# A change to a kernel

A Trainium2 kernel in raw Bass. Each change is traced through the code before it is run; then its result is given, and at the end why.

## The inputs

From the reference program:

~~~python
kernel_name = 'mk_lm_tower_d1_tok_ids768_r4_d7879d'
~~~

The reference program's inputs, by name, type and shape:

~~~text
x: int32 [8, 256]
L0_tok_emb_table: float32 [50257, 64]
L0_tok_spos0: float32 [3, 64]
L0_tok_spos1: float32 [3, 64]
L0_attn_gamma_in: float32 [192]
L0_attn_beta_in: float32 [192]
L0_attn_W_in: float32 [192, 768]
L0_attn_conv_w: float32 [384, 3]
L0_attn_conv_b: float32 [384]
L0_attn_x_proj_w: float32 [2, 384, 44]
L0_attn_dt_w: float32 [2, 12, 384]
L0_attn_dt_b: float32 [2, 384]
L0_attn_A_log: float32 [2, 384, 16]
L0_attn_D_skip: float32 [2, 384]
L0_attn_merge_w: float32 [2]
L0_attn_gamma_out: float32 [384]
L0_attn_beta_out: float32 [384]
L0_attn_W_out: float32 [384, 192]
L0_ffn_router_w: float32 [8, 192]
L0_ffn_probe_w: float32 [24, 192]
L0_ffn_router_emb: float32 [8, 24]
L0_ffn_fatigue: float32 [8]
L0_ffn_energy: float32 [8]
L0_ffn_w_fast1: float32 [8, 192, 768]
L0_ffn_w_slow1: float32 [8, 192, 768]
L0_ffn_h_fast1: float32 [8, 192, 768]
L0_ffn_m_gate1: float32 [8]
L0_ffn_b1: float32 [8, 768]
L0_ffn_w_fast2: float32 [8, 768, 192]
L0_ffn_w_slow2: float32 [8, 768, 192]
L0_ffn_h_fast2: float32 [8, 768, 192]
L0_ffn_m_gate2: float32 [8]
L0_ffn_b2: float32 [8, 192]
~~~

## The kernel

This version passes the check below. Parts that the changes do not touch are left out, as marked.

~~~python
import concourse.bass as bass
from concourse import mybir
from contextlib import ExitStack
FP32 = mybir.dt.float32
BF16 = mybir.dt.bfloat16
I32 = mybir.dt.int32
U32 = mybir.dt.uint32
ALU = mybir.AluOpType
ACT = mybir.ActivationFunctionType
AX = mybir.AxisListType
P = 128
BATCH, SEQ = 8, 256
TOK = BATCH * SEQ
TILES = TOK // P
SUB = 64
NPOS = 3
C = 192
KT, KC = 2, C // 2
DI = 384
DB = DI // P
NS = 16
RANK = 12
GT = 512
NG = TOK // GT
TG = GT // P
SG = GT // SEQ
PAIR = 2
UG = 2 * (NS // PAIR)
NU = NG * UG
IG = UG * DB
ITEMS = NG * IG
E, H = 8, 768
EACH = NU // E
HB = H // P
SEL = 2 * NPOS
STATES, C_BUFS = 4, 3
SP = 3
DR = 24
RC = E + DR + 1 + E
EPS = 1e-5
CH_CONV, CH_CB, CH_DTB, CH_ALOG, CH_D = 0, 3, 4, 6, 38
CH = 40
SHIFT = P.bit_length() - 1
TOP = 2
SLOTS = (TOP * TOK - E) // P + E
AHEAD = 7
HH = H // 2
HP = P // 2
WB = H + HH
WC = WB + HB
GATE_W = DB * GT
SKEW, LINE = 6, 16
DTU_AT = 37856
class Steps:
    def __init__(self, eng, sem, base=0):
        self.eng, self.sem, self.base, self.n = eng, sem, base, 0
    def __call__(self, ins):
        ins.then_inc(self.sem, 1)
        self.n += 1
    def wait(self):
        self.eng.wait_ge(self.sem, self.base + self.n)
    def then(self, ins):
        self(ins)
        self.wait()
def build(nc, tok, emb, spos, pos, chan, w_in, gb_in, xproj, dt_w, gb_out, w_out, merge, w_route, emb_t,
          energy, fatigue, gates12, b1, b2, wf1, ws1, hf1, wf2, ws2, hf2, gates_dram, b_rows, x_rows, y_rows, out):
    ctx = ExitStack()
    with ctx:
        def sb(name, shape, dt=FP32):
            return ctx.enter_context(nc.sbuf_tensor(name, shape, dt))
        def sem(name):
            return ctx.enter_context(nc.semaphore(name))
# ... lines 73 to 91 left out
        zeros = sb("zeros", [P, PAIR, SG])
        ones = sb("ones", [P, P])
        iota_e = sb("iota_e", [P, E])
        iota_i = sb("iota_i", [P, E], I32)
        iota_p = sb("iota_p", [P, P])
        iota_pi = sb("iota_pi", [P, P], I32)
        before = sb("before", [P, P])
# ... lines 99 to 123 left out
        ARENA = 44032
# ... lines 125 to 197 left out
        HOT_B, HOT_A = TOP * TILES * P // 2, TOP * TILES * SLOTS
        PART = TOP * TILES // 4
# ... lines 200 to 202 left out
        w1_at = used[0]
        w1 = cut([E, WC])
        used[0] = w1_at + E * KT * H
        w2_at = used[0]
        w2 = cut([E, HB, C])
        slot_x_t = [cut([2, P]) for _ in range(2)]
        x_cur = [cut([2 * P]) for _ in range(2)]
        w1_cur = [cut([WC]), ln_flat[:, KT * H:KT * H + WC]]
        routed = cut([TILES, RC])
        w_out_sb = cut([DB, C])
        rt = {n: cut([TILES, E]) for n in ("a", "b", "logit", "top", "hot0", "hot1", "gate", "f")}
        rt_i = cut([TILES, E], U32)
        rt_sq = cut([TILES, DR])
        tables = used[0]
        rt_1 = {n: sb("rt1_" + n, [P, TILES]) for n in ("n2", "n", "m", "r", "tp", "d", "e", "s", "g0", "g1")}
        w2_flat = w2.rearrange("p a b c -> p (a b c)")
        w1_all = w1.rearrange("p e a -> p (e a)")
        def y_back(g):
            return w2_flat[:, TG * TOP * C * g:TG * TOP * C * (g + 1)].rearrange("p (t c) -> p t c", t=TG)
        LATE, YT = E // 2, 3
        FREE_W1 = (3, 6, 7)
        gate_back = [dt_all[0][0], dt_all[1][0], dt_all[2][0], dt_all[0][1]]
        used[0] = w2_at + LATE * HB * C
        y_t = [cut([DB, GT]) for _ in range(YT)]
        assert used[0] <= w2_at + E * HB * C
        x_g_t = [ln_flat[0:KC, KT * GT * i:KT * GT * (i + 1)].rearrange("p (k t) -> p k t", k=KT) for i in range(2)]
        h_t = [ln_flat[:, H * i:H * (i + 1)].rearrange("p (a b) -> p a b", b=P) for i in range(2)]
        H_BANKS = (0, 4)
        OUT_BANKS, XT_BANKS, R_BANKS = (3, 5), (0, 3), (2, 7)
        gate_t = ln_flat[0:E, 0:TOK]
        by_et = [ln_flat[:, TOK + E * TILES * i:TOK + E * TILES * (i + 1)] for i in range(8)]
        tot, run_tot, offs, not_first = (m.rearrange("p (e t) -> p e t", e=E) for m in by_et[0:4])
        full, hots, *picked = (m.rearrange("p (t e) -> p t e", e=E) for m in by_et[4:8])
        used[0] = tables
        B2_BANKS, B2_AT = (3, 4, 5, 6, 7, 0, 1, 2), P
        where_f, slot_f, place_f = (cut([TOP, TILES]) for _ in range(3))
        where_i, slot_i, place_i = (cut([TOP, TILES], I32) for _ in range(3))
        past = cut([SLOTS, E], parts=1)
        past_n = cut([SLOTS], parts=1)
        slot_expert = cut([SLOTS], I32, parts=1)
        cnt_i, cnt_s = (cut([E], I32) for _ in range(2))
        n_slots, end_slot, base_row = (cut([E]) for _ in range(3))
        held = cut([SLOTS])
        empty = cut([SLOTS])
        empty_s = cut([SLOTS])
        src_2 = cut([SLOTS], I32)
        src_row = cut([SLOTS], I32)
        dst_row = cut([SLOTS], I32)
        x_g = [cut([TG, C]) for _ in range(NG)]
        sum1 = nc.dram_tensor("summed_first", (E, C, H), FP32, kind="Internal").ap()
        sum2 = nc.dram_tensor("summed_second", (E, P, HB, C), FP32, kind="Internal").ap()
        ps = ctx.enter_context(nc.psum_tensor("ps", [P, 8, 512], FP32))
        Y, X_BANK, T_BANK = 0, 3, 7
        y_ps = ps[:, Y:Y + DB, :].rearrange("p a b -> p (a b)")
        s_tok = sem("tokens_loaded")
        s_front = sem("front_loaded")
        s_par = sem("params_loaded")
# ... lines 260 to 264 left out
        s_sel_t = sem("select_weights_t_ready")
        s_mix_ps = sem("mix_product")
        s_emb = sem("embedding_ready")
        s_ln_in = sem("layer_norm_variance_ready")
        s_rstd_in = sem("layer_norm_rstd_ready")
        s_ident = sem("ident_ready")
        s_setup_v = sem("setup_vector")
        v_step = sem("vector_step")
        a_step = sem("scalar_step")
# ... lines 274 to 314 left out
        s_yv = sem("y_left_banks")
        s_added = sem("layer_output_added")
        s_ln2 = sem("expert_norm_variance_ready")
        s_rstd2 = sem("expert_norm_rstd_ready")
# ... lines 319 to 344 left out
        s_counted = sem("counts_read")
        s_acc = sem("accumulator_started")
        s_slow = sem("slow_weights_staged")
        s_slow_w = sem("slow_weights_scaled")
# ... lines 349 to 386 left out
        WIN_LOADS, PAR_LOADS = 9, 25
        MIX_BANKS, SEL_BANK = (7, 5, 6, 7), 4
        DT_BANK = 2
        BY_ACT = (1, 3, 5)
        FIRST_BANKS = (0, 0, 0, 1, 0, 1, 0, 1)
        c_rows = b_rows
        def unit_of(u):
            g, r = divmod(u, UG)
            return g, r // 2, r % 2
        def alone(eng):
            eng.sem_inc(s_passed, 1)
        block = ctx.enter_context(nc.Block())
        @block.sync
        def _(sp):
            sp.dma_start(tok_sb[:], tok).then_inc(s_tok, 16)
            for i in range(2):
                sp.dma_start(pos_sb[:, 2 * i:2 * (i + 1), :], pos).then_inc(s_front, 16)
            sp.wait_ge(s_setup_v, 1)
            rest = P - KC
            loads = [(chan_sb[:], chan), (w_in_a[0:KC], w_in[:, 0, :]), (w_in_a[KC:P], w_in[0:rest, 1, :]),
# ... lines 407 to 424 left out
            for dst, src in loads[:WIN_LOADS]:
                sp.dma_start(dst, src, allow_slow_non_contiguous=True).then_inc(s_win, 16)
            for g in range(NG):
                sp.wait_ge(s_rows[g], 16 * TG)
            for dst, src in loads[WIN_LOADS:]:
                sp.dma_start(dst, src, allow_slow_non_contiguous=True).then_inc(s_par, 16)
            for g in range(NG):
                if g == 0:
# ... lines 433 to 436 left out
            for j in range(HB):
                sp.dma_start(b1_sb[:, :, j], b1[0, :, P * j:P * (j + 1)].rearrange("e p -> p e"), allow_slow_non_contiguous=True).then_inc(s_b1, 16)
            for g in range(NG):
                sp.wait_ge(s_lb, g + 1)
                for d in range(2):
                    sp.dma_start(c_rows[d, NS * g:NS * (g + 1), :], lb[g % 2][96 + NS * d:96 + NS * (d + 1), :]).then_inc(s_c_st[g % 2], 16)
            def load_c(u):
                g, pair, d = unit_of(u)
                first = NS * g + PAIR * pair
                sp.dma_start(c_bc[u % C_BUFS].rearrange("p n t -> p (n t)"),
                             c_rows[d, first:first + PAIR, :].rearrange("(o n) t -> o (n t)", o=1).to_broadcast([P, PAIR * GT])).then_inc(s_c_ld[u % C_BUFS], 16)
# ... lines 448 to 452 left out
            def stage_slow(e):
                if e:
                    sp.wait_ge(s_summed, 32 * e)
                sp.dma_start(stage1, ws1[e]).then_inc(s_slow, 16)
                sp.dma_start(stage2, ws2[e]).then_inc(s_slow, 16)
            def store_sum(e):
                sp.wait_ge(s_hebb, 32 * (e + 1))
                sp.dma_start(sum1[e].rearrange("(k p) h -> p k h", k=KT), stage1).then_inc(s_summed, 16)
                sp.dma_start(sum2[e], stage2).then_inc(s_summed, 16)
# ... lines 462 to 476 left out
            def load_first(e):
                sp.dma_start(w1[:, e, 0:H], sum1[e, 0:P, :]).then_inc(s_w_ld[e], 16)
                for i in range(2):
                    sp.dma_start(w1[HP * i:HP * (i + 1), e, H:WB], sum1[e, P:C, HH * i:HH * (i + 1)]).then_inc(s_w_ld[e], 16)
            def load_second(e):
                sp.dma_start(w2[:, e], sum2[e]).then_inc(s_w_ld[e], 16)
# ... lines 483 to 507 left out
        def _(pool):
# ... lines 509 to 532 left out
            def times_u(g, d):
                pool.wait_ge(s_dtu_ps, TG * (2 * g + d))
                g_.tensor_tensor(dtu, dt_all[g][d], u_all[g], ALU.mult).then_inc(s_dtu, 1)
            def add_weights(e, first, second, added):
                g_.dma_start(stage1, first[e], accum_op=ALU.add).then_inc(added, 16)
                g_.dma_start(stage2, second[e], accum_op=ALU.add).then_inc(added, 16)
            for i in range(ITEMS):
# ... lines 540 to 543 left out
                if blk == 0:
                    pool.wait_ge(s_c_ld[u % C_BUFS], 16 * (u // C_BUFS + 1))
                e, part = divmod(i - 3 * DB, EACH * DB)
                if part == 1 and 0 <= e < E:
                    pool.wait_ge(s_slow_w, e + 1)
                    add_weights(e, wf1, wf2, s_fast)
                if part == 2 * DB + 1 and 0 <= e < E:
                    pool.wait_ge(s_fast, 32 * (e + 1))
                    add_weights(e, hf1, hf2, s_hebb)
                pool.wait_ge(s_scan, i + 1)
                g_.tensor_tensor(state[i % STATES], state[i % STATES], c_bc[u % C_BUFS], ALU.mult).then_inc(s_mul, 1)
            def gather(s):
                g_.indirect_dma_start(out=slot_rows[:, s, :], out_offset=None, in_=x_rows,
                                      in_offset=bass.IndirectOffsetOnAxis(ap=src_row[:, s:s + 1].bitcast(U32), axis=0)).then_inc(s_gather, 16)
            def gathered(end, n):
                pool.wait_ge(s_gather, 16 * end)
                pool.sem_inc(s_slot_in, n)
            def scatter(s):
                g_.indirect_dma_start(out=y_rows, out_offset=bass.IndirectOffsetOnAxis(ap=dst_row[:, s:s + 1].bitcast(U32), axis=0),
                                      in_=slot_rows[:, s, :], in_offset=None).then_inc(s_scatter, 16)
# ... lines 564 to 581 left out
        def _(dve):
# ... lines 583 to 590 left out
            v.memset(zeros[:], 0.0)
            v.memset(ones[:], 1.0).then_inc(s_setup_v, 1)
            def moments(src, t0, n, m, done):
                for t in range(n):
                    st(v.bn_stats(stats[:, t0 + t, :], src(t)))
                st.wait()
                for t in range(n):
                    last = v.bn_aggr(m[:, t0 + t, :], stats[:, t0 + t, :])
                last.then_inc(done, 1)
            def newton(t0, n, m, root):
                var, r, a, b = m[:, t0:t0 + n, 1], root[:, t0:t0 + n], nt1[:, t0:t0 + n], nt2[:, t0:t0 + n]
                st.then(v.tensor_tensor(a, r, r, ALU.mult))
                st.then(v.scalar_tensor_tensor(b, var, EPS, a, ALU.add, ALU.mult))
                st.then(v.tensor_scalar(a, b, -0.5, 1.5, ALU.mult, ALU.add))
                st.then(v.tensor_tensor(r, r, a, ALU.mult))
            def of_group(g):
                return slice(TG * g, TG * (g + 1))
            def embedded(g, cols, src):
                return v.scalar_tensor_tensor(resid[:, of_group(g), cols], src, float(C) ** 0.5, pos_sb[:, :, cols], ALU.mult, ALU.add)
            def select_logits(g):
                dve.wait_ge(s_rows[g], 16 * TG)
                six = rows[:, of_group(g), 0:SEL].rearrange("p t (i k) -> p t i k", k=NPOS)
                st.then(v.tensor_reduce(sel_m[:, of_group(g)], six, AX.X, ALU.max))
                v.tensor_tensor(sel_d[:, of_group(g)], six, sel_m[:, of_group(g)].unsqueeze(3).to_broadcast([P, TG, 2, NPOS]), ALU.subtract).then_inc(s_sel_d, 1)
            def embed_rows(g):
                if g == 0:
                    dve.wait_ge(s_front, 32)
                st(embedded(g, slice(0, SUB), rows[:, of_group(g), :]))
            def select(g):
                dve.wait_ge(s_sel_e, g + 1)
                st.then(v.tensor_reduce(sel_s[:, of_group(g)], sel_e[:, of_group(g)], AX.X, ALU.add))
                st.then(v.reciprocal(sel_r[:, of_group(g)], sel_s[:, of_group(g)]))
                v.tensor_tensor(sel_w[:, of_group(g)], sel_e[:, of_group(g)], sel_r[:, of_group(g)].unsqueeze(3).to_broadcast([P, TG, 2, NPOS]), ALU.mult).then_inc(s_sel_w, 1)
            def embed_mix(g):
                dve.wait_ge(s_mix_ps, g + 1)
                embedded(g, slice(SUB, C), ps[:, MIX_BANKS[g], :].rearrange("p (t c) -> p t c", t=TG)).then_inc(s_emb, 1)
                dve.wait_ge(s_emb, g + 1)
                st.wait()
                moments(lambda t: resid[:, TG * g + t, :], TG * g, TG, mv, s_ln)
            def norm_first(g):
                group = of_group(g)
                dve.wait_ge(s_rstd, g + 1)
                newton(TG * g, TG, mv, rs)
                st.then(v.tensor_tensor(nt1[:, group], rs[:, group], rs[:, group], ALU.mult))
                v.tensor_tensor(mv2[:, group, 1], mv[:, group, 1], nt1[:, group], ALU.mult).then_inc(s_ln_in, 1)
            def norm_rows(g):
                for t in range(TG * g, TG * (g + 1)):
                    last = v.tensor_scalar(ln_in[:, t, :], resid[:, t, :], mv[:, t, 0:1], rs[:, t:t + 1], ALU.subtract, ALU.mult)
                last.then_inc(s_lnin, 1)
            def norm_second(g):
                dve.wait_ge(s_lnin, g + 1)
                dve.wait_ge(s_rstd_in, g + 1)
                newton(TG * g, TG, mv2, rs2)
                dve.sem_inc(s_rs2, 1)
# ... lines 645 to 659 left out
            def convolve(g):
                for blk in range(DB):
# ... lines 662 to 664 left out
                    cv = conv[g % 2][:, blk, :].rearrange("p (s t) -> p s t", t=SEQ)
                    bank = ps[:, 2 + blk, :]
                    xi = bank.rearrange("p (s t) -> p s t", t=SEQ)
                    st.then(v.tensor_scalar(conv[g % 2][:, blk, :], bank, chan_sb[:, blk, 1:2], chan_sb[:, blk, CH_CB:CH_CB + 1],
                                            ALU.mult, ALU.add))
                    st.then(v.scalar_tensor_tensor(cv[:, :, 1:SEQ], xi[:, :, 0:SEQ - 1], chan_sb[:, blk, 0:1],
# ... lines 671 to 708 left out
            def correction(n):
                w, e = sp_w[n % SP], sp_e[n % SP]
                dve.wait_ge(s_e, n + 1)
                if n in BY_ACT:
                    dve.wait_ge(s_w, BY_ACT.index(n) + 1)
                else:
                    st.then(v.tensor_scalar(w, e, 1.0, None, ALU.add))
                v.scalar_tensor_tensor(w, w, -1.0, e, ALU.add, ALU.subtract).then_inc(s_c, 1)
            def add_pos(n):
                g, d = divmod(n, 2)
                dt = dt_all[g][d]
                dve.wait_ge(s_l, n + 1)
                bank = ps[:, DT_BANK + DB * d:DT_BANK + DB * (d + 1), :].rearrange("p a b -> p (a b)")
                flat = dt.rearrange("p a b -> p (a b)")
                v.scalar_tensor_tensor(flat, bank, 0.0, flat, ALU.max, ALU.add).then_inc(s_pl, 1)
            def subtract_correction(n):
                g, d = divmod(n, 2)
                dt = dt_all[g][d]
                dve.wait_ge(s_pl, n + 1)
                dve.wait_ge(s_c, n + 1)
                v.tensor_tensor(dt, dt, sp_w[n % SP], ALU.subtract).then_inc(s_dt, 1)
            def times_u(d):
                v.tensor_tensor(dtu_b if d else dtu, dt_all[0][d], u_all[0], ALU.mult).then_inc(s_dtu, 1)
# ... lines 732 to 761 left out
            def keep_y(g):
                dve.wait_ge(s_sum, IG * (g + 1))
                v.tensor_copy(y_all[g].rearrange("p t c -> p (t c)"), y_ps).then_inc(s_yv, 1)
            def moments_y(g):
                dve.wait_ge(s_yv, g + 1)
                moments(lambda t: y_all[g][:, t, :], TG * g, TG, mv, s_ln_y)
            def keep_dtu_t(g, d, t):
                n = 8 * g + TG * d + t
                dve.wait_ge(s_dtu_ps, n + 1)
                v.tensor_copy(dtu_t[g % 2][d][:, t, :], ps[:, T_BANK, 0:DI]).then_inc(s_dtu_t, 1)
# ... lines 772 to 782 left out
            def norm_y(g):
                for t in range(TG):
                    i = TG * g + t
                    last = v.tensor_scalar(y_all[g][:, t, :], y_all[g][:, t, :], mv[:, i, 0:1], rs[:, i:i + 1], ALU.subtract, ALU.mult)
                last.then_inc(s_yn, 1)
            def gate_y(g):
                dve.wait_ge(s_gate_ld[g], 16)
                for blk in range(DB):
                    dve.wait_ge(s_yt, DB * g + blk + 1)
                    v.tensor_tensor(y_t[g % YT][:, blk, :], y_t[g % YT][:, blk, :], gate_back[g][:, blk, :], ALU.mult).then_inc(s_yg, 1)
            def add_layer(g):
                dve.wait_ge(s_o_ps, g + 1)
                part = resid[:, TG * g:TG * (g + 1), :]
                v.tensor_tensor(part.rearrange("p (a b) c -> p a (b c)", b=2), part.rearrange("p (a b) c -> p a (b c)", b=2),
                                ps[:, OUT_BANKS[g % 2]:OUT_BANKS[g % 2] + 2, 0:2 * C], ALU.add).then_inc(s_added, 1)
                dve.wait_ge(s_added, g + 1)
                moments(lambda t: resid[:, TG * g + t, :], TG * g, TG, mv2, s_ln2)
            def norm_x(g):
                dve.wait_ge(s_rstd2, g + 1)
                newton(TG * g, TG, mv2, rs2)
                for t in range(TG):
                    i = TG * g + t
                    last = v.tensor_scalar(x_g[g][:, t, :], resid[:, i, :], mv2[:, i, 0:1], rs2[:, i:i + 1], ALU.subtract, ALU.mult)
                last.then_inc(s_xg, 1)
# ... lines 807 to 844 left out
            def by_tile(m):
                return m[:].unsqueeze(2).to_broadcast([P, TILES, E])
            def by_expert(m):
                return m[:].unsqueeze(1).to_broadcast([P, TILES, E])
# ... lines 849 to 883 left out
            st.then(v.tensor_copy(n_slots, cnt_s))
            st.then(v.tensor_tensor_scan(end_slot, ones[:, 0:E], n_slots, 0.0, ALU.mult, ALU.add))
            st(v.tensor_tensor(past, iota_p[0:1, 0:SLOTS].unsqueeze(2).to_broadcast([1, SLOTS, E]),
                               end_slot[0:1, :].unsqueeze(1).to_broadcast([1, SLOTS, E]), ALU.is_ge))
# ... lines 888 to 897 left out
            for k in range(TOP):
                st(v.tensor_reduce(where_f[:, k, :], picked[k], AX.X, ALU.add))
            st.then(v.tensor_reduce(past_n, past, AX.X, ALU.add))
            st(v.tensor_scalar(slot_expert, past_n, float(E - 1), None, ALU.min))
            st.then(v.tensor_copy(where_i, where_f))
            st(v.tensor_scalar(slot_i, where_i, SHIFT, None, ALU.logical_shift_right))
            st.then(v.tensor_scalar(place_i, where_i, P - 1, None, ALU.bitwise_and))
            st(v.tensor_copy(slot_f, slot_i))
            st.then(v.tensor_copy(place_f, place_i))
            def each(m, n):
                return m.rearrange("p k t -> p (k t)").unsqueeze(2).to_broadcast([P, TOP * TILES, n])
            v.tensor_tensor(is_slot, iota_p[:, 0:SLOTS].unsqueeze(1).to_broadcast([P, TOP * TILES, SLOTS]), each(slot_f, SLOTS), ALU.is_equal).then_inc(s_is_slot, 1)
            dve.wait_ge(s_is_slot, 1)
            v.tensor_tensor(hot_a[:, :, 0, :], is_slot, each(row_hi[:], SLOTS), ALU.mult).then_inc(s_hot_a, 1)
            for part in range(4):
                turn = slice(PART * part, PART * (part + 1))
                v.tensor_tensor(hot_b[:, turn, :], iota_p[:].unsqueeze(1).to_broadcast([P, PART, P]), each(place_f, P)[:, turn, :],
                                ALU.is_equal).then_inc(s_place, 1)
            dve.wait_ge(s_held, 1)
            st.then(v.tensor_copy(empty_s, ps[:, 2, 0:SLOTS]))
            st.then(v.tensor_tensor(held, ps[:, 2, SLOTS:2 * SLOTS], empty_s, ALU.add))
            st(v.tensor_scalar(src_2, held, -1.0, 0.0, ALU.add, ALU.max))
            st.then(v.tensor_scalar(empty, held, 0.0, None, ALU.is_equal))
            v.tensor_scalar(src_row, src_2, 1, None, ALU.logical_shift_right).then_inc(s_src, 1)
            st.then(v.tensor_tensor(empty_s, empty, spare[:], ALU.mult))
            v.scalar_tensor_tensor(dst_row, held, -1.0, empty_s, ALU.add, ALU.add).then_inc(s_dst, 1)
            for first, bank, n in ((5, 0, 3), (0, 3, 5)):
                part = resid[:, 2 * first:2 * (first + n), :].rearrange("p (a b) c -> p a (b c)", b=2)
                last = v.tensor_tensor(part, part, ps[:, bank:bank + n, B2_AT:B2_AT + 2 * C], ALU.add)
            last.then_inc(s_acc, 1)
            def relu(s, half):
                dve.wait_ge(s_h_ps, s + 1)
                if not isinstance(s, int) or s >= 2:
                    dve.wait_ge(s_o2, s)
                bias = w1_cur[half][:, WB:WC]
                for i in range(2):
                    hid = h_t[half][:, 3 * i:3 * (i + 1), :]
                    added = v.tensor_tensor(hid, ps[:, H_BANKS[half] + i, 0:HH].rearrange("p (a b) -> p a b", b=P),
                                            bias[:, 3 * i:3 * (i + 1)].unsqueeze(2).to_broadcast([P, 3, P]), ALU.add)
                    if i == 0:
                        added.then_inc(s_hb, 1)
                        dve.wait_ge(s_hb, s + 1)
                    else:
                        added.then_inc(s_hr, 1)
                        dve.wait_ge(s_hr, s + 1)
                    v.scalar_tensor_tensor(hid, hid, 0.0, hid, ALU.max, ALU.mult).then_inc(s_h[i], 1)
            def keep(s):
                dve.wait_ge(s_o2, s + 2)
                row = slot_rows[:, bass.ds(s, 1), :].rearrange("p a c -> p (a c)") if not isinstance(s, int) else slot_rows[:, s, :]
                v.tensor_copy(row, ps[:, 3, 0:C]).then_inc(s_y, 1)
            dve.sem_inc(s_y, 1)
            relu(0, 0)
            with dve.Fori(0, (SLOTS - 1) // 2) as pair:
                for i in range(2):
                    relu(2 * pair + 1 + i, 1 - i)
                    keep(2 * pair + i)
            keep(SLOTS - 1)
            for g in range(NG):
                dve.wait_ge(s_back[g], 16)
                if g == 0:
                    dve.wait_ge(s_acc, 1)
                if g:
                    tiles = slice(TG * g, TG * (g + 1))
                    for t in range(TG):
                        i = g * TG + t
                        st(v.scalar_tensor_tensor(resid[:, i, :], y_back(g)[:, t, 0:C], rt_1["g0"][:, i:i + 1], resid[:, i, :], ALU.mult, ALU.add))
                    dve.wait_ge(s_scaled, g)
                    st.wait()
                    v.tensor_tensor(resid[:, tiles, :], resid[:, tiles, :], y_back(g)[:, :, C:2 * C], ALU.add).then_inc(s_final, 1)
                    continue
                for k in range(TOP):
                    for t in range(TG):
                        i = g * TG + t
                        last = v.scalar_tensor_tensor(resid[:, i, :], y_back(g)[:, t, C * k:C * k + C], rt_1[f"g{k}"][:, i:i + 1],
                                                      resid[:, i, :], ALU.mult, ALU.add)
                        if k == 0:
                            st(last)
                    if k == 0:
                        st.wait()
                last.then_inc(s_final, 1)
        @block.scalar
        def _(act):
            a = nc.scalar
            a.preload_act_table_set("natural_log_exp_and_others")
            st = Steps(act, a_step)
            def rstd(t0, n, m, root, ready, k, done):
                act.wait_ge(ready, k)
                st.then(a.activation(nt2[:, t0:t0 + n], m[:, t0:t0 + n, 1], ACT.Ln, bias=eps_sb[:]))
                a.activation(root[:, t0:t0 + n], nt2[:, t0:t0 + n], ACT.Exp, scale=-0.5).then_inc(done, 1)
            act.wait_ge(s_mix_z, 1)
            for t in range(TG):
                for i in range(2):
                    row = SEL * t + NPOS * i
                    act.dma_start(mix_w[row:row + NPOS, t, SUB * i:SUB * (i + 1)],
                                  spos[:, NPOS * SUB * i:NPOS * SUB * (i + 1)].rearrange("o (k c) -> (o k) c", k=NPOS)).then_inc(s_mix_w, 16)
            act.wait_ge(s_setup_v, 1)
            def select_exp(g):
                group = slice(TG * g, TG * (g + 1))
                act.wait_ge(s_sel_d, g + 1)
                a.activation(sel_e[:, group], sel_d[:, group], ACT.Exp).then_inc(s_sel_e, 1)
            def keep_sel_t(g):
                act.wait_ge(s_sel_ps, g + 1)
                if g >= 2:
                    act.wait_ge(s_mix_ps, g - 1)
                a.activation(sel_t[g % 2], ps[0:TG * SEL, SEL_BANK, P * g:P * (g + 1)], ACT.Copy).then_inc(s_sel_t, 1)
            def first_root(g):
                rstd(TG * g, TG, mv, rs, s_ln, g + 1, s_rstd)
            def second_root(g):
                rstd(TG * g, TG, mv2, rs2, s_ln_in, g + 1, s_rstd_in)
            def norm_in(g):
                act.wait_ge(s_rs2, g + 1)
                if g >= 2:
                    act.wait_ge(s_xn_ps, g - 1)
                for t in range(TG):
                    i = g * TG + t
                    st(a.activation(xn[g % 2][:, t, 0:C], ln_in[:, i, :], ACT.Copy, scale=rs2[:, i:i + 1]))
                st.wait()
                a.activation(xn[g % 2][:, :, C:2 * P], xn[g % 2][:, :, P:C], ACT.Copy).then_inc(s_xn, 1)
            def keep_xn_t(g):
                act.wait_ge(s_xn_ps, g + 1)
                if g >= 2:
                    act.wait_ge(s_z, DB * (g - 1))
                    act.wait_ge(s_xi, DB * (g - 1))
                for k in range(2):
                    a.activation(xn_t[g % 2][:, k, :], ps[:, k, :], ACT.Identity, scale=gb_in_sb[:, k, 0:1],
                                 bias=gb_in_sb[:, k, 1:2]).then_inc(s_xn_t, 1)
            def keep_z(g, blk, func):
                act.wait_ge(s_z, DB * g + blk + 1)
                a.activation(sz[g][:, blk, :], ps[:, 5 + blk, :], func).then_inc(s_sz, 1)
            def keep_u(g, blk):
                act.wait_ge(s_conv, DB * g + blk + 1)
                a.activation(u_all[g][:, blk, :], conv[g % 2][:, blk, :], ACT.Silu).then_inc(s_u, 1)
            def keep_lb(g):
                act.wait_ge(s_lb_ps, g + 1)
                if g >= 2:
                    act.wait_ge(s_c_st[g % 2], 32)
                a.activation(lb[g % 2], ps[:, 0, :], ACT.Identity, scale=row_scale[:], bias=row_one[:]).then_inc(s_lb, 1)
# ... lines 1035 to 1089 left out
            def keep_first_dtu_t(i):
                act.wait_ge(s_dtu_ps, i + 1)
                a.activation(dtu_t[0][i // TG][:, i % TG, :], ps[:, FIRST_BANKS[i], 0:DI], ACT.Copy).then_inc(s_dtu_t, 1)
            def keep_bt(g):
                act.wait_ge(s_bt_ps, g + 1)
                a.activation(bt[:, TG * g:TG * (g + 1), :], ps[:, 1, 0:TG * 2 * NS].rearrange("p (t n) -> p t n", t=TG), ACT.Copy).then_inc(s_bt, 1)
# ... lines 1096 to 1126 left out
            def scale_x(u):
                g, pair, d = unit_of(u)
                act.wait_ge(s_dtu_t, 8 * g + TG * (d + 1))
                if u >= 2:
                    act.wait_ge(s_x_ps, DB * (u - 1))
                for t in range(TG):
                    col = NS * d + PAIR * pair
                    a.activation(x_t[u % 2][:, t, :], dtu_t[g % 2][d][:, t, :], ACT.Copy, scale=bt[:, TG * g + t, col:col + 1])
                for t in range(TG):
                    col = NS * d + PAIR * pair + 1
                    last = a.activation(b_diag[u % 2][:, t, :], ident[:], ACT.Copy, scale=bt[:, TG * g + t, col:col + 1])
                last.then_inc(s_x_t, 1)
            def exps(u):
                g, pair, d = unit_of(u)
                lo, hi = (1, SEQ) if d == 0 else (0, SEQ - 1)
                for blk in range(DB):
                    if u >= 2:
                        act.wait_ge(s_scan, DB * (u - 2) + blk + 1)
                    out_a = decay[d][blk].rearrange("p n (s t) -> p n s t", t=SEQ)
                    src = dt_all[g][d][:, blk, :].rearrange("p (s t) -> p s t", t=SEQ)
                    for n in range(PAIR):
                        last = a.activation(out_a[:, n, :, lo:hi], src[:, :, lo:hi], ACT.Exp,
                                            scale=neg_a[:, blk, d, PAIR * pair + n:PAIR * pair + n + 1])
                    last.then_inc(s_decay, 1)
            def scale_slow(e):
                act.wait_ge(s_slow, 32 * (e + 1))
                for staged, parts, row in ((stage1, KC, 0), (stage2, P, 1)):
                    last = a.activation(staged, staged, ACT.Copy, scale=mg_sb[0:parts, row, e:e + 1])
                last.then_inc(s_slow_w, 1)
            def edges(d):
                for blk in range(DB):
                    edge = decay[d][blk].rearrange("p n (s t) -> p n s t", t=SEQ)[:, :, :, 0 if d == 0 else SEQ - 1]
                    last = a.activation(edge, zeros[:], ACT.Copy)
                last.then_inc(s_edge, 1)
# ... lines 1161 to 1189 left out
            def keep_y_t(g):
                act.wait_ge(s_yt_ps, g + 1)
                if g >= YT:
                    act.wait_ge(s_o_ps, g - YT + 1)
                for blk in range(DB):
                    a.activation(y_t[g % YT][:, blk, :], ps[:, blk, :], ACT.Identity, scale=gb_out_sb[:, 0, blk:blk + 1],
                                 bias=gb_out_sb[:, 1, blk:blk + 1]).then_inc(s_yt, 1)
            def store_x(g):
                act.wait_ge(s_xg, g + 1)
                act.dma_start(x_rows[GT * g:GT * (g + 1), :].rearrange("(t p) c -> p t c", p=P), x_g[g]).then_inc(s_xs, 16)
            def keep_x_g_t(g):
                act.wait_ge(s_xg_ps, g + 1)
                if g >= 2:
                    act.wait_ge(s_r_ps, g - 1)
                bank = XT_BANKS[g % 2]
                a.activation(x_g_t[g % 2], ps[0:KC, bank:bank + KT, :], ACT.Copy).then_inc(s_xg_t, 1)
            def keep_routed(g):
                act.wait_ge(s_r_ps, g + 1)
                a.activation(routed[:, TG * g:TG * (g + 1), :],
                             ps[:, R_BANKS[g % 2], :].rearrange("p (t c) -> p t c", t=TG)[:, :, 0:RC], ACT.Copy).then_inc(s_r, 1)
            def rstd_x(g):
                rstd(TG * g, TG, mv2, rs2, s_ln2, g + 1, s_rstd2)
# ... lines 1212 to 1244 left out
            a.activation(rt_1["e"][:], rt_1["d"][:], ACT.Exp).then_inc(s_ge, 1)
            for part in range(4):
                act.wait_ge(s_gt_ps, part + 1)
                a.activation(gate_t[:, GT * part:GT * (part + 1)], ps[0:E, 3 + part, :], ACT.Copy).then_inc(s_gt, 1)
            act.wait_ge(s_is_slot, 1)
            for k in range(TOP):
                rows_k = slice(TILES * k, TILES * (k + 1))
                a.activation(hot_a[:, rows_k, 1, :], is_slot[:, rows_k, :], ACT.Copy, scale=row_lo[:, k:k + 1]).then_inc(s_hot_a, 1)
            def copy_x(s, half):
                act.wait_ge(s_slot_in, s + 1)
                if not isinstance(s, int) or s >= 2:
                    act.wait_ge(s_xt_ps, s - 1)
                row = slot_rows[:, bass.ds(s, 1), :].rearrange("p a c -> p (a c)")
                a.activation(x_cur[half][:, 0:C], row, ACT.Copy)
                a.activation(x_cur[half][:, C:2 * P], row[:, P:C], ACT.Copy).then_inc(s_xc, 1)
            def keep_x_t(s, half):
                act.wait_ge(s_xt_ps, s + 1)
                if not isinstance(s, int) or s >= 2:
                    act.wait_ge(s_h_ps, s - 1)
                a.activation(slot_x_t[half], ps[:, 2, 0:2 * P].rearrange("p (k t) -> p k t", t=P), ACT.Copy).then_inc(s_xt, 1)
            def copy_w(s, half):
                e = a.value_load(slot_expert[0:1, bass.ds(s, 1)], min_val=0, max_val=E - 1)
                act.wait_ge(s_w1, e + 1)
                if not isinstance(s, int) or s >= 2:
                    act.wait_ge(s_hr, s - 1)
                a.activation(w1_cur[half], w1_all[:, bass.ds(e * WC, WC)], ACT.Copy).then_inc(s_wc, 1)
            act.wait_ge(s_dst, 1)
            act.wait_ge(s_bias, 1)
            copy_w(0, 0)
            copy_x(0, 0)
            keep_x_t(0, 0)
            copy_x(1, 1)
            copy_w(1, 1)
            copy_x(2, 0)
            keep_x_t(1, 1)
            with act.Fori(0, (SLOTS - 3) // 2) as pair:
                for i in range(2):
                    s = 2 * pair + 1 + i
                    copy_w(s + 1, i)
                    copy_x(s + 2, 1 - i)
                    keep_x_t(s + 1, i)
            copy_w(SLOTS - 1, 0)
            keep_x_t(SLOTS - 1, 0)
            for g in range(1, NG):
                act.wait_ge(s_back[g], 16)
                for t in range(TG):
                    y = y_back(g)[:, t, C:2 * C]
                    last = a.activation(y, y, ACT.Copy, scale=rt_1["g1"][:, TG * g + t:TG * g + t + 1])
                last.then_inc(s_scaled, 1)
        @block.tensor
        def _(pe):
            t_ = nc.tensor
            mm = t_.matmul
            def transpose(o, src, parts, start=True, at=0):
                return mm(o, src, ident[at:at + parts, at:at + parts], start=start, stop=True, is_transpose=True, skip_group_check=True)
            pe.wait_ge(s_ident, 1)
            def select_transpose(g):
                pe.wait_ge(s_sel_w, g + 1)
                transpose(ps[0:TG * SEL, SEL_BANK, P * g:P * (g + 1)], sel_w[:, TG * g:TG * (g + 1)].rearrange("p t i k -> p (t i k)"), P).then_inc(s_sel_ps, 1)
            def mix_product(g):
                if g == 0:
                    pe.wait_ge(s_mix_w, 16 * 2 * TG)
                pe.wait_ge(s_sel_t, g + 1)
                if g == 3:
                    pe.wait_ge(s_emb, 1)
                mm(ps[:, MIX_BANKS[g], :], sel_t[g % 2], mix_w.rearrange("p t c -> p (t c)"), start=True, stop=True).then_inc(s_mix_ps, 1)
            def norm_transposes(g):
                pe.wait_ge(s_xn, g + 1)
                for t in range(TG):
                    for k in range(2):
                        last = transpose(ps[:, k, P * t:P * t + P], xn[g % 2][:, t, P * k:P * k + P], P)
                last.then_inc(s_xn_ps, 1)
            def in_products(g, blocks):
                x = xn_t[g % 2]
                for b in blocks:
                    if g:
                        pe.wait_ge(s_conv if b < DB else s_sz, DB * (g - 1) + b % DB + 1)
                    mm(ps[:, 2 + b, :], w_in_a[:, P * b:P * b + P], x[:, 0, :], start=True, stop=False)
                for i, b in enumerate(blocks):
                    part = slice(HP * i, HP * (i + 1))
                    mm(ps[:, 2 + b, :], w_in_b[part, P * b:P * b + P], x[part, 1, :], start=False, stop=True).then_inc(s_xi if b < DB else s_z, 1)
            for g in range(2):
                select_transpose(g)
                mix_product(g)
            norm_transposes(0)
            select_transpose(2)
            mix_product(2)
            pe.wait_ge(s_win, 16 * WIN_LOADS)
            pe.wait_ge(s_xn_t, 2)
            in_products(0, (0, 1))
            select_transpose(3)
            mix_product(3)
            in_products(0, (2,))
            norm_transposes(1)
            pe.wait_ge(s_emb, 3)
            in_products(0, (3, 4))
            pe.wait_ge(s_emb, 4)
            in_products(0, (5,))
            pe.wait_ge(s_xn_t, 4)
            in_products(1, (3, 4))
            in_products(1, (5,))
            norm_transposes(2)
            in_products(1, (0, 1))
            in_products(1, (2,))
            pe.wait_ge(s_xn_t, 6)
            norm_transposes(3)
            for g in range(2, NG):
                pe.wait_ge(s_xn_t, 2 * (g + 1))
                for blk in range(DB):
                    in_products(g, (blk, DB + blk))
            def projections(g):
                pe.wait_ge(s_u, DB * (g + 1))
                if g == 0:
                    pe.wait_ge(s_xn_t, 2 * NG)
                if g:
                    pe.wait_ge(s_lb, g)
                for blk in range(DB):
                    last = mm(ps[:, 0, :], w_x[:, blk, :], u_all[g][:, blk, :], start=blk == 0, stop=blk == DB - 1)
                last.then_inc(s_lb_ps, 1)
            pe.wait_ge(s_par, 16 * PAR_LOADS)
# ... lines 1365 to 1367 left out
            pe.wait_ge(s_esq, 1)
            mm(ps[:, 1, 0:E], ones[0:DR, :], emb_sq[:], start=True, stop=True)
            for k in range(KT):
                last = mm(ps[0:KC, 1, (1 + k) * E:(2 + k) * E], w_probe[:, KC * k:KC * k + KC], emb_t_sb[:], start=True, stop=True)
            last.then_inc(s_rset, 1)
            def dtu_transposes(src, t, at):
                for blk in range(DB):
                    c = at + P * blk
                    last = transpose(ps[:, c // GT, c % GT:c % GT + P], src[:, blk, P * t:P * t + P], P)
                last.then_inc(s_dtu_ps, 1)
            def first_dtu_transposes(i):
                d, t = divmod(i, TG)
                pe.wait_ge(s_dtu, d + 1)
                before_i = [j for j in range(i) if FIRST_BANKS[j] == FIRST_BANKS[i]]
                if before_i:
                    pe.wait_ge(s_dtu_t, before_i[-1] + 1)
                elif FIRST_BANKS[i] == 0:
                    pe.wait_ge(s_lb, NG)
                else:
                    pe.wait_ge(s_bt, NG)
                dtu_transposes(dtu_b if d else dtu, t, FIRST_BANKS[i] * GT)
            for g in range(NG):
                pe.wait_ge(s_lb, g + 1)
                for d in range(2):
                    for blk in range(DB):
                        if g:
                            pe.wait_ge(s_pl, 2 * (g - 1) + d + 1)
                        mm(ps[:, DT_BANK + DB * d + blk, :], dt_w_sb[:, d, P * blk:P * blk + P],
                           lb[g % 2], start=True, stop=True).then_inc(s_dt_ps, 1)
                    if d == 0 and g + 1 < NG:
                        projections(g + 1)
# ... lines 1399 to 1407 left out
            def x_blocks_of(i):
# ... lines 1409 to 1414 left out
                if i >= 2:
                    pe.wait_ge(s_scan, i - 1)
                bank = X_BANK + PAIR * (i % 2)
                for t in range(TG):
                    transpose(ps[:, bank, P * t:P * t + P], x_t[u % 2][:, t, cols], P)
                for t in range(TG):
                    last = mm(ps[:, bank + 1, P * t:P * t + P], dtu_t[g % 2][d][:, t, cols], b_diag[u % 2][:, t, :], start=True, stop=True)
                last.then_inc(s_x_ps, 1)
            def add(i):
                g, k = divmod(i, IG)
                blk = i % DB
                pe.wait_ge(s_mul, i + 1)
                if g and k == 0:
                    pe.wait_ge(s_yv, g)
                for n in range(PAIR):
                    for t in range(TG):
                        c = t * DB + blk
                        first = k == 0 and n == 0 and (t == 0 or c // 4 != (c - DB) // 4)
                        last = transpose(y_ps[:, P * c:P * c + P], state[i % STATES][:, n, P * t:P * t + P], P, start=first)
                last.then_inc(s_sum, 1)
            def skip_term(g, t):
                for blk in range(DB):
                    c = t * DB + blk
                    mm(y_ps[:, P * c:P * c + P], u_all[g][:, blk, P * t:P * t + P], skip[:, blk, :], start=False, stop=True,
                       skip_group_check=True)
            for i in range(2, TG + 2):
                first_dtu_transposes(i)
            pe.wait_ge(s_skip, 1)
            LAG = 3
# ... lines 1444 to 1465 left out
            def y_transposes(g):
                pe.wait_ge(s_yn, g + 1)
                if g:
                    pe.wait_ge(s_yt, DB * g)
                for t in range(TG):
                    for blk in range(DB):
                        last = transpose(ps[:, blk, P * t:P * t + P], y_all[g][:, t, P * blk:P * blk + P], P)
                last.then_inc(s_yt_ps, 1)
            def out_product(g):
                pe.wait_ge(s_w_out, 16)
                pe.wait_ge(s_yg, DB * (g + 1))
                if g >= 2:
                    pe.wait_ge(s_added, g - 1)
                for t in range(TG):
                    for blk in range(DB):
                        last = mm(ps[:, OUT_BANKS[g % 2] + t // 2, C * (t % 2):C * (t % 2) + C], y_t[g % YT][:, blk, P * t:P * t + P], w_out_sb[:, blk, :],
                                  start=blk == 0, stop=blk == DB - 1)
                last.then_inc(s_o_ps, 1)
            def x_g_transposes(g):
                pe.wait_ge(s_wr, 1)
                pe.wait_ge(s_xg, g + 1)
                if g == 0:
                    pe.wait_ge(s_yt, DB * NG)
                if g == 1:
                    pe.wait_ge(s_added, NG - 1)
                if g >= 2:
                    pe.wait_ge(s_xg_t, g - 1)
                for t in range(TG):
                    for k in range(KT):
                        last = transpose(ps[0:KC, XT_BANKS[g % 2] + k, P * t:P * t + P], x_g[g][:, t, KC * k:KC * k + KC], P)
                last.then_inc(s_xg_ps, 1)
            def route(g):
                pe.wait_ge(s_xg_t, g + 1)
                if g >= 2:
                    pe.wait_ge(s_r, g - 1)
                for t in range(TG):
                    for k in range(KT):
                        last = mm(ps[:, R_BANKS[g % 2], P * t:P * t + RC], x_g_t[g % 2][:, k, P * t:P * t + P], w_route_sb[:, k, :],
                                  start=k == 0, stop=k == KT - 1)
                last.then_inc(s_r_ps, 1)
            y_transposes(0)
            y_transposes(1)
            out_product(0)
            y_transposes(2)
            out_product(1)
            y_transposes(3)
            out_product(2)
            out_product(3)
            x_g_transposes(0)
            x_g_transposes(1)
            route(0)
            x_g_transposes(2)
            route(1)
            x_g_transposes(3)
            route(2)
            route(3)
            pe.wait_ge(s_hots, 1)
            hot_cols = hots.rearrange("p t e -> p (t e)")
            mm(ps[:, 0, 0:TILES * E], before[:], hot_cols, start=True, stop=True)
            mm(ps[:, 1, 0:TILES * E], ones[:], hot_cols, start=True, stop=True).then_inc(s_cnt, 1)
            pe.wait_ge(s_gate, 1)
            for part in range(4):
                for t in range(TG):
                    last = transpose(ps[0:E, 3 + part, P * t:P * t + P], rt["gate"][:, TG * part + t, :], P)
                last.then_inc(s_gt_ps, 1)
            pe.wait_ge(s_gt, 4)
            pe.wait_ge(s_counted, 1)
            for i in range(TILES):
                bank = B2_BANKS[i // 2]
                mm(ps[:, bank, B2_AT + C * (i % 2):B2_AT + C * (i % 2 + 1)], gate_t[:, P * i:P * i + P], b2_sb[:], start=True, stop=True,
                   skip_group_check=True)
            pe.wait_ge(s_hot_a, 1 + TOP)
            for i in range(TOP * TILES):
                if i % PART == 0:
                    pe.wait_ge(s_place, i // PART + 1)
                last = mm(ps[:, 2, 0:2 * SLOTS], hot_b[:, i, :], hot_a[:, i, :, :].rearrange("p h b -> p (h b)"), start=i == 0, stop=i == TOP * TILES - 1)
            last.then_inc(s_held, 1)
            pe.wait_ge(s_acc, 1)
            w2_all = w2.rearrange("p e a b -> p (e a b)")
            def expert_of(s):
                return t_.value_load(slot_expert[0:1, bass.ds(s, 1)], min_val=0, max_val=E - 1)
            def x_transposes(s, half):
                pe.wait_ge(s_xc, s + 1)
                for k in range(2):
                    last = transpose(ps[:, 2, P * k:P * k + P], x_cur[half][:, P * k:P * k + P], P)
                last.then_inc(s_xt_ps, 1)
            def first_product(s, half):
                pe.wait_ge(s_wc, s + 1)
                pe.wait_ge(s_xt, s + 1)
                if not isinstance(s, int) or s >= 2:
                    pe.wait_ge(s_hr, s - 1)
                for j in range(HB):
                    mm(ps[:, H_BANKS[half] + j // 3, P * (j % 3):P * (j % 3) + P], w1_cur[half][:, P * j:P * j + P], slot_x_t[half][:, 0, :],
                       start=j % 3 == 0, stop=False, skip_group_check=True)
                for j in range(HB // 2):
                    for i in range(2):
                        rows = slice(HP * i, HP * (i + 1))
                        last = mm(ps[:, H_BANKS[half] + i, P * j:P * j + P], w1_cur[half][rows, H + P * j:H + P * (j + 1)], slot_x_t[half][rows, 1, :],
                                  start=False, stop=True, skip_group_check=True)
                last.then_inc(s_h_ps, 1)
            def second_product(s, half, e):
                pe.wait_ge(s_w2, e + 1)
                pe.wait_ge(s_h[0], s + 1)
                pe.wait_ge(s_y, s + 1)
                for j in range(HB):
                    if j == HB // 2:
                        pe.wait_ge(s_h[1], s + 1)
                    last = mm(ps[:, 3, 0:C], h_t[half][:, j, :], w2_all[:, bass.ds(e * (HB * C) + j * C, C)], start=j == 0, stop=j == HB - 1)
                last.then_inc(s_o2, 1)
            pe.wait_ge(s_dst, 1)
# ... lines 1576 to 1580 left out
            def slot(s, half):
                first_product(s, half)
                if not (isinstance(s, int) and s == SLOTS - 1):
                    x_transposes(s + 1, 1 - half)
                second_product(s - 1, 1 - half, expert_of(s - 1))
# ... lines 1586 to 1591 left out
def _positions():
    import numpy as np
    depth = C // 2
    depths = (np.arange(depth, dtype=np.float32) / np.float32(depth))[None, :]
    rates = (np.float32(1.0) / np.power(np.float32(10000.0), depths)).astype(np.float32)
    rad = np.arange(SEQ, dtype=np.float32)[:, None] * rates
    table = np.concatenate([np.sin(rad), np.cos(rad)], axis=-1).astype(np.float32)
    return np.ascontiguousarray(table.reshape(SEQ // P, P, C).transpose(1, 0, 2))
def kernel(**inputs):
# ... lines 1601 to 1604 left out
    def per_channel(m, blocks):
        return m.reshape((blocks, m.shape[0] // blocks) + m.shape[1:]).swapaxes(0, 1)
    def per_expert(m, blocks):
        return m.reshape(E, blocks, m.shape[1] // blocks, m.shape[2]).transpose(0, 2, 1, 3)
# ... lines 1609 to 1639 left out
    aps = {k: nc.dram_tensor(k, m.shape, mybir.dt.from_np(m.dtype), kind="ExternalInput").ap() for k, m in arrays.items()}
    out = nc.dram_tensor("out", (TOK, C), FP32, kind="ExternalOutput").ap()
    gates_dram = nc.dram_tensor("gates_dram", (NG, P, GATE_W), FP32, kind="Internal").ap()
    b_rows = nc.dram_tensor("b_rows", (2, NG * NS, GT), FP32, kind="Internal").ap()
    x_rows = nc.dram_tensor("x_rows", (TOK, C), FP32, kind="Internal").ap()
    y_rows = nc.dram_tensor("y_rows", (TOP * TOK + SLOTS * P, C), FP32, kind="Internal").ap()
# ... lines 1646 to 1649 left out
~~~

## The check

Each version is built for the chip and then run in the instruction-level simulator with its race detector on. The run must end, and the outputs must be finite and agree with the reference within bounds. A version can fail by a data race, a semaphore race, a deadlock, NaN or inf, wrong values, a read of memory that it has not written, or a refusal by the build. The simulator fills memory that was never written with NaN and refuses most reads of bytes that still belong to an earlier tile.

## Change 1, to the kernel above

~~~diff
--- before.py
+++ after.py
@@ -228,7 +228,7 @@
         x_g_t = [ln_flat[0:KC, KT * GT * i:KT * GT * (i + 1)].rearrange("p (k t) -> p k t", k=KT) for i in range(2)]
         h_t = [ln_flat[:, H * i:H * (i + 1)].rearrange("p (a b) -> p a b", b=P) for i in range(2)]
         H_BANKS = (0, 4)
-        OUT_BANKS, XT_BANKS, R_BANKS = (3, 5), (0, 3), (2, 7)
+        OUT_BANKS, XT_BANKS, R_BANKS, FREE_BANK = (3, 5), (0, 3), (2, 7), 6
         gate_t = ln_flat[0:E, 0:TOK]
         by_et = [ln_flat[:, TOK + E * TILES * i:TOK + E * TILES * (i + 1)] for i in range(8)]
         tot, run_tot, offs, not_first = (m.rearrange("p (e t) -> p e t", e=E) for m in by_et[0:4])
@@ -1298,6 +1298,10 @@
             def transpose(o, src, parts, start=True, at=0):
                 return mm(o, src, ident[at:at + parts, at:at + parts], start=start, stop=True, is_transpose=True, skip_group_check=True)
             pe.wait_ge(s_ident, 1)
+            pe.wait_ge(s_setup_v, 1)
+            def stay_awake(n, bank):
+                for _ in range(n):
+                    mm(ps[:, bank, 0:P], ones[:], ones[:], start=True, stop=True, skip_group_check=True)
             def select_transpose(g):
                 pe.wait_ge(s_sel_w, g + 1)
                 transpose(ps[0:TG * SEL, SEL_BANK, P * g:P * (g + 1)], sel_w[:, TG * g:TG * (g + 1)].rearrange("p t i k -> p (t i k)"), P).then_inc(s_sel_ps, 1)
@@ -1323,9 +1327,13 @@
                 for i, b in enumerate(blocks):
                     part = slice(HP * i, HP * (i + 1))
                     mm(ps[:, 2 + b, :], w_in_b[part, P * b:P * b + P], x[part, 1, :], start=False, stop=True).then_inc(s_xi if b < DB else s_z, 1)
-            for g in range(2):
-                select_transpose(g)
-                mix_product(g)
+            stay_awake(30, 0)
+            select_transpose(0)
+            mix_product(0)
+            stay_awake(18, 0)
+            select_transpose(1)
+            mix_product(1)
+            stay_awake(6, 0)
             norm_transposes(0)
             select_transpose(2)
             mix_product(2)
@@ -1512,13 +1520,18 @@
             out_product(2)
             out_product(3)
             x_g_transposes(0)
+            stay_awake(3, R_BANKS[0])
             x_g_transposes(1)
+            stay_awake(1, R_BANKS[0])
             route(0)
+            pe.wait_ge(s_added, NG)
+            stay_awake(4, FREE_BANK)
             x_g_transposes(2)
             route(1)
             x_g_transposes(3)
             route(2)
             route(3)
+            stay_awake(24, FREE_BANK)
             pe.wait_ge(s_hots, 1)
             hot_cols = hots.rearrange("p t e -> p (t e)")
             mm(ps[:, 0, 0:TILES * E], before[:], hot_cols, start=True, stop=True)
@@ -1534,12 +1547,14 @@
                 bank = B2_BANKS[i // 2]
                 mm(ps[:, bank, B2_AT + C * (i % 2):B2_AT + C * (i % 2 + 1)], gate_t[:, P * i:P * i + P], b2_sb[:], start=True, stop=True,
                    skip_group_check=True)
+            stay_awake(8, 1)
             pe.wait_ge(s_hot_a, 1 + TOP)
             for i in range(TOP * TILES):
                 if i % PART == 0:
                     pe.wait_ge(s_place, i // PART + 1)
                 last = mm(ps[:, 2, 0:2 * SLOTS], hot_b[:, i, :], hot_a[:, i, :, :].rearrange("p h b -> p (h b)"), start=i == 0, stop=i == TOP * TILES - 1)
             last.then_inc(s_held, 1)
+            stay_awake(16, 1)
             pe.wait_ge(s_acc, 1)
             w2_all = w2.rearrange("p e a b -> p (e a b)")
             def expert_of(s):
~~~

### Trace

1. The hunks, in order.
- Hunk 1 adds the constant `FREE_BANK = 6`.
- Hunk 2 adds `pe.wait_ge(s_setup_v, 1)` and `stay_awake(n, bank)`: n matmuls of `ones` by `ones` into `ps[:, bank, 0:P]`, `start=True`, with no semaphore increment.
- Hunk 3 unrolls the g = 0, 1 loop and adds 30, 18 and 6 such matmuls into bank 0.
- Hunk 4 adds 3 and 1 into bank 2, a wait `s_added >= 4`, then 4 and 24 into bank 6.
- Hunk 5 adds 8 into bank 1 after the b2 products and 16 into bank 1 after the `s_held` group.

2. Operands. `ones` is a `[128, 128]` fp32 SBUF tensor and the output is 128 fp32 columns of one PSUM bank, which is legal for TensorE. Is `ones` written before the first read? `v.memset(ones[:], 1.0).then_inc(s_setup_v, 1)` writes it, and the new `pe.wait_ge(s_setup_v, 1)` waits on that increment. It is the only printed increment of that semaphore. Each output element is 128.0, which is finite. No wait is removed by hunk 3, since the order of `select_transpose` and `mix_product` is kept.

3. Bank 0 at the start. Does another engine touch bank 0 during the 54 matmuls? `SEL_BANK` is 4 and `MIX_BANKS` are 7, 5, 6, 7. The first printed reader of bank 0 is `keep_xn_t(0)`, behind `act.wait_ge(s_xn_ps, 1)`. That increment sits on the last transpose of `norm_transposes(0)`, issued after all 54. The Trainium skill, page "PSUM — Partial Sum Buffer", states that matmuls start and complete in program order. The transposes use `start=True` and overwrite columns 0 to 511, so none of the 128.0 values remain.

4. Bank 2, `stay_awake(3, 2)` after `x_g_transposes(0)`. The earlier reader is `keep_y_t(g)`, which reads `ps[:, blk, :]` for blk 0, 1, 2 and increments `s_yt` on each. `x_g_transposes(0)` holds `pe.wait_ge(s_yt, DB * NG)`, a count of 12, which covers the last read of bank 2 (g = 3, blk = 2). What runs beside the dummies? `keep_x_g_t(0)` reads banks 0 and 1, and `add_layer` reads banks 3, 4 or 5, 6. The next reader of bank 2 is `keep_routed(0)`, behind `s_r_ps >= 1`. `route(0)` opens t = 0 with `start=k == 0` over columns 0 to RC − 1 = 40, which are the columns of that tile that `keep_routed` reads. The four dummies are overwritten where it matters.

5. Bank 6. `out_product(1)` and `out_product(3)` write `OUT_BANKS[1] + t // 2`, banks 5 and 6, columns 0 to 383, and `add_layer(3)` reads them and increments `s_added` to 4. The new `pe.wait_ge(s_added, NG)` precedes `stay_awake(4, 6)`, which orders the write after that read. Can the wait hang? `add_layer(3)` needs `s_o_ps >= 4`, issued earlier by PE. The order of the DVE calls is in left-out lines 807 to 844. The printed bodies of `add_layer` and `norm_x` wait on nothing from `x_g_transposes(2)` or later. For `stay_awake(24, 6)`, banks in use are XT (0, 1, 3, 4) and R (2, 7). Bank 6 is next written by the gate transposes (`3 + part`, part 3), later on PE, and read behind `s_gt_ps`. No printed access overlaps.

6. Bank 1, `stay_awake(8, 1)`. Which b2 tiles land in bank 1? `B2_BANKS[i // 2]` with (3, 4, 5, 6, 7, 0, 1, 2): i = 0, 1 go to bank 3, i = 6, 7 to bank 6, i = 12, 13 to bank 1, i = 14, 15 to bank 2. The columns are `B2_AT + C * (i % 2)`: 128 to 319 and 320 to 511. The dummies write columns 0 to 127, so do they destroy the b2 data? The bytes are disjoint. `start=True` clears the written-bits of the bank and leaves the data, and nothing accumulates onto the b2 columns afterwards. The values survive. The earlier contents of columns 0 to 127 are the counts from `mm(ps[:, 1, 0:TILES * E], ones[:], hot_cols)`. Their read is behind `pe.wait_ge(s_counted, 1)`, which precedes the b2 loop; the increment itself is left out. DVE's read of the b2 columns comes after `dve.wait_ge(s_held, 1)`, and `s_held` is on a matmul issued after these 8. This group is ordered on both sides.

7. Bank 1, `stay_awake(16, 1)`. It is issued directly after `last.then_inc(s_held, 1)` and before `pe.wait_ge(s_acc, 1)`. What does DVE do after `s_held`? It copies from bank 2, forms `src_row` and `dst_row` in seven small instructions, then runs the loop `((5, 0, 3), (0, 3, 5))`. First trip: `ps[:, 0:3, 128:512]`, banks 0, 1, 2, added into `resid` tiles 10 to 15. Second trip: `ps[:, 3:8, 128:512]`, with `s_acc` on it. The first trip reads bank 1 on all 128 partitions.

8. Does anything order the 16 writes against that read? DVE's printed waits between `s_held` and the add are `st.then` waits on its own `v_step`. The dummies carry no increment, and `s_held` was attached to the matmul before them, so DVE cannot know they have finished. In the other direction PE waits on `s_acc` only after the 16 are issued. The two accesses are unordered both ways.

9. Do disjoint columns (0 to 127 against 128 to 511) make that safe? The Trainium skill, page "PSUM — Partial Sum Buffer", states that two engines on one bank and quadrant collide whether they touch the same bytes or disjoint columns, and that guarding must be by bank and quadrant. Both accesses cover all four quadrants of bank 1. In the passing version the last PE write to bank 2, also columns below 128, is covered by `s_held`, and PE then stops at `s_acc`, so no PE write was unordered against this read. The change introduces the first such write. Whether the two overlap in time depends on the schedule: 16 fp32 matmuls against seven chained DVE steps, both a few microseconds at most. The missing ordering exists on every schedule.

10. Remaining uses. After `s_acc`, `first_product` writes banks 0, 1 or 4, 5 with `start=j % 3 == 0`, which clears the bits before its first write to each bank, so the leftover 128.0 in bank 1 is overwritten. No semaphore count changes, as the dummies increment nothing.

11. Weighing. Steps 2 to 6 close on printed waits, apart from the DVE order in step 5, which shows no printed cycle. Step 8 leaves a TensorE write to bank 1 unordered with the VectorE read of bank 1. The data bytes are disjoint, so values would be right in a run that does not flag it. The forecast is a data race reported as a PSUM bank conflict between `stay_awake(16, 1)` and the add from `ps[:, 0:3, B2_AT:B2_AT + 2 * C]`.

Verdict before the run: it fails with a data race (chance of passing: 17 in 100).

### Result

The version failed with a data race.

~~~text
PsumBankConflict: PSUM bank conflict (core 0): DVE READ(ps) and the earlier PE WRITE(ps) both use PSUM bank 1, partitions 0-31, and nothing orders them: the earlier instruction is PE instruction #3694 and engine DVE is only synchronized with PE instructions through #3679.
Prior Instruction I-9197 :  PE Matmult out=[dt.float32@ps_set+512:[[4096, 128], [1, 128]]] in=[dt.float32@ones_set:[[128, 128], [1, 128]], dt.float32@ones_set:[[128, 128], [1, 128]]] start_tensor_calc=True stop_tensor_calc=True tile_size=(128, 128) tile_position=(0, 0) 
Current Instruction I-2855 : DVE TensorTensor out=[dt.float32@resid_set+1920:[[3072, 128], [1, 1152]]] in=[dt.float32@resid_set+1920:[[3072, 128], [1, 1152]], dt.float32@ps_set+128:[[4096, 128], [512, 3], [1, 384]]] op=AluOpType.add 
~~~

## Trying a fix

Steps 7 to 9 found this: I-9197 is a dummy of `stay_awake(16, 1)`, PE #3694, and I-2855 the first add. DVE's sync ends at #3679, likely the `s_held` matmul. Every bank is read before `s_acc`, so the dummies need an increment that DVE awaits.

~~~diff
--- before.py
+++ after.py
@@ -922,4 +922,5 @@
             st.then(v.tensor_tensor(empty_s, empty, spare[:], ALU.mult))
             v.scalar_tensor_tensor(dst_row, held, -1.0, empty_s, ALU.add, ALU.add).then_inc(s_dst, 1)
+            dve.wait_ge(s_held, 2)
             for first, bank, n in ((5, 0, 3), (0, 3, 5)):
                 part = resid[:, 2 * first:2 * (first + n), :].rearrange("p (a b) c -> p a (b c)", b=2)
@@ -1302,5 +1303,6 @@
             def stay_awake(n, bank):
                 for _ in range(n):
-                    mm(ps[:, bank, 0:P], ones[:], ones[:], start=True, stop=True, skip_group_check=True)
+                    last = mm(ps[:, bank, 0:P], ones[:], ones[:], start=True, stop=True, skip_group_check=True)
+                return last
             def select_transpose(g):
                 pe.wait_ge(s_sel_w, g + 1)
@@ -1555,5 +1557,5 @@
                 last = mm(ps[:, 2, 0:2 * SLOTS], hot_b[:, i, :], hot_a[:, i, :, :].rearrange("p h b -> p (h b)"), start=i == 0, stop=i == TOP * TILES - 1)
             last.then_inc(s_held, 1)
-            stay_awake(16, 1)
+            stay_awake(16, 1).then_inc(s_held, 1)
             pe.wait_ge(s_acc, 1)
             w2_all = w2.rearrange("p e a b -> p (e a b)")
~~~

The last dummy raises `s_held` to 2 and DVE waits for 2 before either add, so all 16 writes precede the read. The dummies wait on nothing from DVE after `s_held`, so no cycle forms. The second increment follows the first in PE order, which keeps the wait for 1 sound. The later writes stay behind `s_acc`. The remaining risk is a use of `s_held` in a left-out line, or a later fault that this one hid. Chance of passing: 92 in 100.

The patched version passed the check.

The run confirms that `s_held >= 2` orders all 16 dummies before both adds, in the simulator; the patched version was not run on a chip. The patch cures the fault and keeps every dummy. It gives up overlap: both adds now wait for the last dummy. An increment that DVE awaits is not the only cure, as the try has it: issuing the group after `pe.wait_ge(s_acc, 1)` would also order it, not run, but it would leave that wait unfilled. If a left-out line uses `s_held`, it caused no failure in this run.

## Why change 1 failed

The rule that decides the case is in the Trainium skill, page "PSUM — Partial Sum Buffer": two engines on one bank and quadrant at the same time collide even at disjoint columns. In the original kernel PE issued no matmul between `s_held` and its `s_acc` wait, which protected the add.

A chip would be harmed whenever the two accesses overlap: that page reports status 1004 and mostly wrong data for the reader. The overlap on a chip is not run.

The trace in hindsight. Steps 7 to 9 decided it, naming the same write, read and bank as the message.

Step 11 is false for a chip in "values would be right in a run that does not flag it": the PSUM page reports wrong reads near the edge of the overlap even without the error.

Step 5 (DVE call order) and step 6 (the `s_counted` increment) rested on left-out lines, and the durations in step 9 were a guess. The patched version keeps the dummy groups of steps 3 to 6 and the `s_added` wait, which settles the doubts of steps 5 and 6 for the simulator only; the durations stay unmeasured. The trace named no second fault.

To carry over. When filler matmuls are placed after a matmul that carries a semaphore increment, list the banks that the engine released by that increment goes on to read or write. Unused columns of such a bank are not free in the quadrants that the engine accesses: the filler and that access need a wait between them, in one direction or the other, or the filler needs another bank or other quadrants.
